# A change to a kernel

A Trainium2 kernel in raw Bass. Each change is traced through the code before it is run; then its result is given, and at the end why.

## The inputs

From the reference program:

~~~python
kernel_name = 'mk_flamingo_gated_d1_seqx_r4_21a56a'
~~~

The reference program's inputs, by name, type and shape:

~~~text
x: float32 [2, 1024, 256]
ctx_1024: float32 [2, 77, 256]
g_xattn: float32 [1]
g_ffn: float32 [1]
L0_xattn_Wq: float32 [256, 1024]
L0_xattn_Wkv: float32 [256, 2048]
L0_xattn_Wo: float32 [1024, 256]
L0_xattn_null_kv: float32 [2, 64]
L0_xattn_q_scale: float32 [64]
L0_xattn_k_scale: float32 [64]
L0_xattn_ln_in_g: float32 [256]
L0_xattn_ln_in_b: float32 [256]
L0_xattn_ln_ctx_g: float32 [256]
L0_xattn_ln_ctx_b: float32 [256]
L0_xattn_ln_out_g: float32 [256]
L0_xattn_ln_out_b: float32 [256]
L0_ffn_Wm: float32 [3072, 256]
L0_ffn_Wp: float32 [256, 3072]
L0_ffn_Wc1: float32 [64, 256]
L0_ffn_Wc2: float32 [3072, 64]
~~~

## The kernel

This version passes the check below. Parts that the changes do not touch are left out, as marked.

~~~python
from contextlib import ExitStack
import concourse.bass as bass
from concourse import mybir
F32 = mybir.dt.float32
F32R = mybir.dt.float32r
I32 = mybir.dt.int32
ALU = mybir.AluOpType
ACT = mybir.ActivationFunctionType
AX = mybir.AxisListType
P = 128
HEADS, HD = 16, 64
SCALE = 8.0
LN_EPS = 1e-5
NORM_EPS = 1e-12
R = 0.7
RSQRT_GUESS = float(0x5F3759DF)
SPREAD = 64
class Chain:
    def __init__(self, eng, sem):
        self.eng, self.sem, self.n = eng, sem, 0
    def put(self, instruction):
        self.n += 1
        instruction.then_inc(self.sem, 1)
    def do(self, instruction):
        self.put(instruction)
        self.eng.wait_ge(self.sem, self.n)
def rsqrt(dve, do, y, v, t):
    yi = y.bitcast(I32)
    do(dve.tensor_scalar(yi, v.bitcast(I32), 1, None, ALU.arith_shift_right))
    do(dve.tensor_scalar(yi, yi, -1.0, RSQRT_GUESS, ALU.mult, ALU.add))
    for _ in range(3):
        do(dve.tensor_tensor(t, y, y, ALU.mult))
        do(dve.scalar_tensor_tensor(t, t, -0.5, v, ALU.mult, ALU.mult))
        do(dve.scalar_tensor_tensor(y, t, 1.5, y, ALU.add, ALU.mult))
def flamingo_block(nc, x, ctx_in, g_xattn, g_ffn, Wq, Wkv, Wo, null_kv, q_scale, k_scale,
                   ln_in_g, ln_in_b, ln_ctx_g, ln_ctx_b, ln_out_g, ln_out_b,
                   WmT, WpT, Wc1T, Wc2T, WqT, out):
    B, N, D = x.shape
    J = ctx_in.shape[1]
    KEYS = J + 1
    PACK = HEADS * KEYS
    KT = (PACK + P - 1) // P
    PAIRS = HEADS // 2
    INNER = HEADS * HD
    TILES = B * N // P
    TPB = TILES // B
    CT = 4
    CW = CT * P
    CH = TILES // CT
    CPB = CH // B
    DK = D // P
# ... lines 52 to 67 left out
    with es:
        def sem(name):
            return es.enter_context(nc.semaphore(name))
# ... lines 71 to 89 left out
        part_i = place("part_i", [P, 1], I32)
        flag = place("flag", [1, 1], I32)
        G = place("G", [P, D], F32)
        TB = place("TB", [P, D], F32)
# ... lines 94 to 97 left out
        rows = place("rows", [7, D], F32, o_rows)
# ... lines 99 to 107 left out
        AB = DK * PACK * 4
# ... lines 109 to 117 left out
        Wqh = place("Wqh", [P, DK, INNER], F32R)
        Wql = place("Wql", [P, DK, INNER], F32R)
        o_end = top[0]
        o_sq = top[0]
        sq_a = place("sq_a", [P, INNER], F32)
# ... lines 123 to 134 left out
        sq = (sq_a, place("sq_b", [P, INNER], F32))
        wq_raw = place("wq_raw", [P, DK, INNER], F32, o_vw)
        Wkv_s = place("Wkv_s", [P, DK, 2 * INNER], F32, o_vw + 8192)
        wqT = place("wqT", [P, PAIRS, D], F32, o_vw + 3 * 8192)
        ksq = place("ksq", [KEYS, B, INNER], F32, o_vw + 4 * 8192)
        kn = place("kn", [KEYS, B, INNER], F32, o_a)
        cT = place("cT", [P, DK, B * J], F32, o_a + 2 * AB)
        cx = place("cx", [J, B, D], F32, o_a + 2 * AB + 2048)
        cz = place("cz", [J, B, D], F32, o_a + 2 * AB + 4096)
# ... lines 144 to 174 left out
        ps = es.enter_context(nc.psum_tensor("ps", [P, 8, 512], F32))
# ... lines 176 to 181 left out
        def cuts(t):
            return [slice(0, P), slice(P, D)] if t == TILES - 1 else [slice(0, D)]
# ... lines 184 to 187 left out
        def cols(name, n):
            col[name] = slice(used[0], used[0] + n)
# ... lines 190 to 193 left out
        gates = cols("gates", 2)
        tg = cols("tg", 2)
        par = cols("par", 14)
        in_gb = par.rearrange("p (k a) -> p a k", k=DK)[:, 0:2, :]
        cx_gb = par.rearrange("p (k a) -> p a k", k=DK)[:, 2:4, :]
# ... lines 199 to 202 left out
        mv_x = cols("mv_x", 2 * (TILES - CT)).rearrange("p (k s) -> p k s", k=TILES - CT)
        vr_x = cols("vr_x", 2 * (TILES - CT)).rearrange("p (s k) -> p s k", s=2)
        rs_all = cols("rs_all", B + TILES)
        nb_all = cols("nb_all", B + TILES)
        rs_x, nb_x = rs_all[:, B:], nb_all[:, B:]
# ... lines 208 to 237 left out
        TOK = CH * CW
        gx = later("gx", [P, DK, TOK])
# ... lines 240 to 247 left out
        gidx_i = later("gidx_i", [P, FULL], I32)
        gfid = later("gfid", [P, FTF])
        gfid_i = later("gfid_i", [P, FTF], I32)
        gones = later("gones", [P, P])
        gr = later("gr", [HID, B, P])
        gmask = later("gmask", [P, 4, B, FTF])
        g_act, g_hist, g_new, g_comb = (gmask[:, a].rearrange("p b j -> p (b j)") for a in range(4))
        gdiff = later("gdiff", [P, B * FTF])
        gck = later("gck", [P, FTF])
        grank = later("grank", [P, 2, FTF])
        gs = later("gs", [P, 32])
        gout = later("gout", [P, 2, CT, D])
        x_in = [sem(f"x_in{g}") for g in range(len(XG))]
        gate_in, wq_in, wk_in, wv_in, wo_in, wqT_in, ctx_dma, par_in, nullk_in, wm_in, wc_in = map(
            sem, ("gate_in", "wq_in", "wk_in", "wv_in", "wo_in", "wqT_in", "ctx_dma", "par_in", "nullk_in", "wm_in",
                  "wc_in"))
        y_out = [sem(f"y_out{c}") for c in range(CH)]
        y_last = sem("y_last")
        consts = sem("consts")
        zeroed = sem("zeroed")
        pool_chain, dve_chain, act_chain = sem("pool_chain"), sem("dve_chain"), sem("act_chain")
# ... lines 269 to 274 stand in the diff
            sem, ("pe_q", "squared", "ss_ready", "rq_max", "rq_guess", "rq_ready"))
        pe_scores, scaled, exped, den_ready, normed = map(
            sem, ("pe_scores", "scaled", "exped", "den_ready", "normed"))
        pe_pT, p_hi, p_lo = sem("pe_pT"), sem("p_hi"), sem("p_lo")
        pe_vw, o_copied, o_added, u_ready, x1_ready = map(sem, ("pe_vw", "o_copied", "o_added", "u_ready", "x1_ready"))
        var_ready, rs_guess, rs_ready = sem("var_ready"), sem("rs_guess"), sem("rs_ready")
        out_in = sem("out_in")
        gb_in, qk_ready, kss_ready, kr_guess = map(sem, ("gb_in", "qk_ready", "kss_ready", "kr_guess"))
        filled, pe_par, z_first = sem("filled"), sem("pe_par"), sem("z_first")
        wm_hi, wm_lo, wp_hi, wp_lo = map(sem, ("wm_hi", "wm_lo", "wp_hi", "wp_lo"))
        zf_ready, pe_cT, xc_hi, xc_lo = map(sem, ("zf_ready", "pe_cT", "xc_hi", "xc_lo"))
        pe_h, h_hi, h_lo, pe_y, y_ready = map(sem, ("pe_h", "h_hi", "h_lo", "pe_y", "y_ready"))
        y_scaled, y_added = sem("y_scaled"), sem("y_added")
        cz_ready, pe_czT, cT_ready, pe_k, k_copied, k_squared, khat_ready = map(
            sem, ("cz_ready", "pe_czT", "cT_ready", "pe_k", "k_copied", "k_squared", "khat_ready"))
        pe_kT, kb_put, pe_a, a_hi, a_lo = map(sem, ("pe_kT", "kb_put", "pe_a", "a_hi", "a_lo"))
        pe_v, vb_ready, nullv_put, pe_vwp, vw_hi, vw_lo = map(
            sem, ("pe_v", "vb_ready", "nullv_put", "pe_vwp", "vw_hi", "vw_lo"))
        search_pe, search_dve, ck_copied, flag_ready, wc_cut = map(
            sem, ("search_pe", "search_dve", "ck_copied", "flag_ready", "wc_cut"))
        g_w, g_h, g_relu, g_y, g_add, g_small, g_pe, g_copy, g_iota, g_out, g_sum, g_z, g_turn = map(
            sem, ("g_w", "g_h", "g_relu", "g_y", "g_add", "g_small", "g_pe", "g_copy", "g_iota", "g_out", "g_sum",
                  "g_z", "g_turn"))
        G_PE = 1 + 2 * B + 1
        G_SMALL = 2 + B + 3
        held = sem("held")
# ... lines 301 to 307 stand in the diff
        A_BANK = (7, 5, 6, 4, 7, 5, 6, 4, 7, 5, 6, 4)
        VWJ = [(b, m) for b in range(B) for m in range(0, KT, 2)]
        VW_BANK = [(2, 3)[n % 2] for n in range(len(VWJ))]
        QP = [(0, 1), (2, 3), (2, 3)] + [(0, 1)] * (TILES - 3)
        KTB = ((6, 4), (0, 1))
# ... lines 313 to 320 left out
        def kb_block(b, g, s):
            return KB[HD * s:HD * s + HD, b, 4 * g:4 * g + 4, KEYS * s:KEYS * s + KEYS]
        def kt_block(b, g, half):
            return ps[half, KTB[b][g], 0:4 * KEYS].rearrange("p (i j) -> p i j", i=4)
        block = es.enter_context(nc.Block())
        def general_dve(dve):
# ... lines 327 to 339 left out
            for t in range(TILES):
# ... lines 341 to 343 left out
                dve.tensor_copy(gx[:, :, P * t:P * t + P], ps[:, t % 2, 0:D].rearrange("p (k n) -> p k n", k=DK)).then_inc(g_z, 1)
# ... lines 345 to 352 left out
            with dve.Fori(0, 3) as s:
                at = [2]
                def do(ins):
                    at[0] += 1
                    ins.then_inc(g_sum, 1)
                    dve.wait_ge(g_sum, s * K + at[0])
                do(dve.memset(gn[:, :, :], 0.0))
                dve.memset(gs[:, 30:31], 0.0)
                with dve.Fori(0, FTF) as j:
                    n0 = CH * (s * FTF + j)
                    for c in range(CH):
# ... lines 364 to 366 left out
                        src = ps[:, 4 + 2 * (c % 2):6 + 2 * (c % 2), :]
                        dve.tensor_tensor(dst, dst, src, ALU.add).then_inc(g_add, 1)
# ... lines 369 to 372 left out
                for b in range(B):
                    do(dve.tensor_scalar(gr[:, b, :], ps[0:HID, 7, b:b + 1].to_broadcast([HID, P]), 0.0, None,
# ... lines 375 to 402 left out
                do(dve.scalar_tensor_tensor(gx[:, :, :], gx[:, :, :], done, gn[:, :, :], ALU.mult, ALU.add))
# ... lines 404 to 411 left out
            for t in range(TILES):
# ... lines 413 to 415 left out
                dve.scalar_tensor_tensor(gout[:, t // CT % 2, t % CT, :], ps[:, t % 2, 0:D], tg[:, 1:2],
                                         resid[:, t, :], ALU.mult, ALU.add).then_inc(g_out, 1)
        @block.sync
        def _(sp):
            def x_load(g):
# ... lines 421 to 434 stand in the diff
            sp.dma_start(wqT[:, :, :], WqT.rearrange("(i p) n -> p i n", p=P)).then_inc(wqT_in, 16)
            sp.dma_start(Wo_s[:, :, :], Wo.rearrange("(i p) n -> p i n", p=P)).then_inc(wo_in, 16)
            with nc.allow_non_contiguous_dma(reason="rows of parameters"):
                sp.dma_start(G[:, :], ln_out_g.partition_broadcast(P)).then_inc(out_in, 16)
                sp.dma_start(TB[:, :], ln_out_b.partition_broadcast(P)).then_inc(out_in, 16)
                for a in range(2):
                    sp.dma_start(w_c1[:, :, HID * a:HID * a + HID],
                                 Wc1T.rearrange("(k p) h -> p k h", p=P)).then_inc(wc_in, 16)
            x_load(2)
            x_load(3)
            sp.wait_ge(pe_vwp, len(VWJ))
            sp.dma_start(wp_raw[:, :, :], wp_v[:, 0:FT, :]).then_inc(wm_in, 16)
            sp.dma_start(wm_raw[:, :, :], wm_v[:, :, 0:ITER]).then_inc(wm_in, 16)
            sp.wait_ge(pe_vw, TILES)
            for a in range(2):
                sp.dma_start(w_c2[HID * a:HID * a + HID, :], Wc2T).then_inc(wc_in, 16)
            for c in range(CH - 1):
                sp.wait_ge(y_ready, min(CT * c + CT, 9))
                if c == 2:
                    sp.wait_ge(y_added, 3)
                sp.dma_start(ot[c], yo[:, c % 2, :, :]).then_inc(y_out[c], 16)
            c = CH - 1
            for k0, k1, n, done in ((0, CT - 1, 6, y_out[c]), (CT - 1, CT, 8, y_last)):
                sp.wait_ge(y_added, n)
                sp.dma_start(ot[c][:, k0:k1, :], yo[:, c % 2, k0:k1, :]).then_inc(done, 16)
            sp.wait_ge(flag_ready, 1)
            go = sp.value_load(flag[0:1, 0:1])
            with sp.If(go > 0):
                with sp.Fori(0, 3) as s:
                    with sp.Fori(0, FTF) as j:
                        sp.wait_ge(g_y, CH * (s * FTF + j) + CH)
                        sp.dma_start(gwm[:, :, :], wm_v[:, :, bass.ds(j * P, P)]).then_inc(g_w, 16)
                        sp.dma_start(gwp[:, :], WpT[bass.ds(j * P, P), :]).then_inc(g_w, 16)
                for c in range(CH):
                    sp.wait_ge(g_out, CT * c + CT)
                    sp.dma_start(ot[c], gout[:, c % 2, :, :]).then_inc(g_out2[c], 16)
                for c in range(CH):
                    sp.wait_ge(g_out2[c], 16)
            with sp.Else():
                sp.nop()
            sp.wait_ge(y_last, 16)
            for c in range(CH):
                sp.wait_ge(y_out[c], 16)
        @block.gpsimd
        def _(pool):
# ... lines 480 to 483 left out
            with nc.allow_non_contiguous_dma(reason="the null key for every head"):
                for b in range(B):
                    pool.dma_start(kn[J:KEYS, b, :].rearrange("o (h d) -> o h d", h=HEADS),
                                   null_kv[0:1, :].unsqueeze(1).to_broadcast([1, HEADS, HD])).then_inc(nullk_in, 16)
# ... lines 488 to 491 left out
            def xn_low(c):
                pool.wait_ge(xn_full, DK * c + DK)
# ... lines 494 to 496 left out
            def normalise(t):
                pool.wait_ge(den_ready, t + 1)
                pool.tensor_tensor(
                    E[:, t % 2, 0:PACK].rearrange("p (h j) -> p h j", h=HEADS),
                    E[:, t % 2, 0:PACK].rearrange("p (h j) -> p h j", h=HEADS),
                    rden[:, t % 2, :].unsqueeze(2).to_broadcast([P, HEADS, KEYS]),
                    ALU.mult).then_inc(normed, 1)
            def add_attention(s):
# ... lines 505 to 507 left out
                do(pool.tensor_tensor(u[:, s % 2, :], u[:, s % 2, :], G[:, :], ALU.mult))
                do(pool.tensor_tensor(u[:, s % 2, :], u[:, s % 2, :], TB[:, :], ALU.add))
                pool.tensor_tensor(resid[:, s, :], resid[:, s, :], u[:, s % 2, :],
                                   ALU.add).then_inc(x1_ready, 1)
            def quarters(n):
                return [slice(n // 4 * i, n // 4 * i + n // 4) for i in range(4)]
# ... lines 514 to 524 left out
            xn_low(0)
            pool.memset(VB[:, PAIRS - 2:, :, :], 0.0).then_inc(zeroed, 1)
            xn_low(1)
            do(pool.memset(ones_b[:, :], 0.0))
            for s in range(2):
                do(pool.memset(ones_b[HD * s:HD * s + HD, HD * s:HD * s + HD], 1.0))
# ... lines 531 to 546 stand in the diff
                    wp_low(0)
                    wp_low(1)
                if t in TURN:
                    xn_low(TURN[t])
                normalise(t)
                add_attention(t - 2)
            for t in range(TILES, TILES + 2):
                add_attention(t - 2)
            pool.wait_ge(wc_in, 16 * 4)
            thirds = [slice(ITER * n, ITER * n + ITER) for n in range(3)]
# ... lines 557 to 562 left out
            for t in range(9, TILES):
                for n, cut in enumerate(cuts(t)):
# ... lines 565 to 568 left out
            go = pool.value_load(flag[0:1, 0:1])
            with pool.If(go > 0):
                pool.iota(gidx_i[:, :], pattern=[[1, FULL]], base=0, channel_multiplier=0).then_inc(g_iota, 1)
                pool.iota(gfid_i[:, :], pattern=[[P, FTF]], base=0, channel_multiplier=1).then_inc(g_iota, 1)
                pool.wait_ge(g_iota, 3)
            with pool.Else():
# ... lines 575 to 588 stand in the diff
                    act.wait_ge(pe_xT, 2)
                for t in range(CT * g + k0, CT * g + k1):
                    act.activation(z[:, t % CT, :], resid[:, t, :], ACT.Identity, scale=rs_x[:, t:t + 1],
# ... lines 592 to 611 stand in the diff
            def squared_keys(b):
                act.wait_ge(k_copied, 2 * b + 2)
                act.wait_ge(nullk_in, 16 * B)
                act.activation(ksq[:, b, :], kn[:, b, :], ACT.Square).then_inc(k_squared, 1)
            def key_norms():
                act.wait_ge(kss_ready, 1)
                chain[0] += 1
                act.activation(krt, kss, ACT.Ln).then_inc(act_chain, 1)
                act.wait_ge(act_chain, chain[0])
                act.activation(krk, krt, ACT.Exp, scale=-0.5).then_inc(kr_guess, 1)
            def values(g):
# ... lines 623 to 625 left out
                src = ps[:, VBK[g], 0:n * B * J].rearrange("p (i b j) -> p i b j", i=n, b=B)
                for s in range(2):
                    half = slice(HD * s, HD * s + HD)
                    at = P + KEYS * s
                    act.activation(VB[half, i0:i0 + n, :, at:at + J], src[half, :, :, :], ACT.Copy).then_inc(vb_ready, 1)
            def key_blocks(b):
                act.wait_ge(zeroed, 1)
                act.wait_ge(qk_ready, 1)
                for g in range(2):
                    act.wait_ge(pe_kT, PAIRS * b + 4 * g + 4)
                    for s in range(2):
                        half = slice(HD * s, HD * s + HD)
                        act.activation(kb_block(b, g, s), kt_block(b, g, half), ACT.Copy,
                                       scale=qk[half, :]).then_inc(kb_put, 1)
# ... lines 640 to 650 left out
            def xn_high(c):
                act.wait_ge(xn_full, DK * c + DK)
                act.activation(xnh[c][:, :, :], xf[:, :, :], ACT.Copy).then_inc(xn_hi, 1)
            def squares(i):
# ... lines 655 to 657 left out
                b0 = QP[i][0]
                act.activation(sq[i % 2][:, :], ps[:, b0:b0 + 2, :].rearrange("p b n -> p (b n)"),
                               ACT.Square).then_inc(squared, 1)
            def query_norms(r):
                t0, t1 = RG[r]
                act.wait_ge(rq_max, r + 1)
                act.activation(rqt[:, 0:HEADS * (t1 - t0)], ss[:, HEADS * t0:HEADS * t1], ACT.Ln).then_inc(act_chain, 1)
                chain[0] += 1
                act.wait_ge(act_chain, chain[0])
                act.activation(rq[:, HEADS * t0:HEADS * t1], rqt[:, 0:HEADS * (t1 - t0)], ACT.Exp,
                               scale=-0.5).then_inc(rq_guess, 1)
            def row_norms(t):
                (n0, n1), par = norms(t), t % 2
                act.wait_ge(var_ready, t - 1)
                act.activation(rt_n[:, par, n0:n1], var_n[:, par, n0:n1], ACT.Ln).then_inc(act_chain, 1)
                chain[0] += 1
                act.wait_ge(act_chain, chain[0])
                act.activation(rs_n[:, t, n0:n1], rt_n[:, par, n0:n1], ACT.Exp, scale=-0.5).then_inc(rs_guess, 1)
            def exps(t):
                act.wait_ge(scaled, 3 * t + 3)
                act.activation(E[:, t % 2, 0:PACK], E[:, t % 2, 0:PACK], ACT.Exp).then_inc(exped, 1)
# ... lines 679 to 683 left out
            def norm_out(s):
# ... lines 685 to 691 left out
                act.activation(u[:, par, :], ob[:, par, :], ACT.Identity, scale=rs_n[:, t, 1:2],
                               bias=nb_n[:, t, 1:2]).then_inc(u_ready, 1)
            def norm_x(c):
                act.wait_ge(nbx_ready, 2)
                act.wait_ge(pe_xT, c - 1)
                for s in range(QT * c, QT * c + QT):
                    act.activation(z[:, s % CT, :], resid[:, s, :], ACT.Identity, scale=rs_x[:, s:s + 1],
                                   bias=nb_x[:, s:s + 1]).then_inc(z_more, 1)
# ... lines 700 to 708 left out
            def ffn_in(f, k0=0, k1=CT):
# ... lines 710 to 714 left out
                for k in range(k0, k1):
                    s = CT * f + k
                    act.activation(z[:, k, :], resid[:, s, :], ACT.Identity, scale=rs_f[:, s:s + 1],
                                   bias=nb_f[:, s:s + 1]).then_inc(zf_ready, 1)
# ... lines 719 to 725 left out
                act.activation(hh[f][:, j, :], ps[:, hidden_bank(n), :], ACT.Relu,
                               accum_out=hs[:, j, f:f + 1]).then_inc(h_hi, 1)
            def wm_high(h):
                act.wait_ge(wm_in, 32)
                act.wait_ge(pe_scores, 3 * 4)
                act.activation(Wmh[:, h, :], wm_raw[:, h, :], ACT.Copy).then_inc(wm_hi, 1)
# ... lines 732 to 750 stand in the diff
            squares(1)
            key_blocks(0)
            key_blocks(1)
# ... lines 754 to 759 stand in the diff
            values_out(0)
            first_z(1, 2, 4)
            for n in range(4, 7):
                a_high(n)
            values_out(1)
            a_high(7)
            xn_high(2)
# ... lines 767 to 770 left out
            xn_high(3)
# ... lines 772 to 775 left out
            squares(4)
            for n in range(5, 7):
                values_out(n)
            squares(5)
            norm_x(4)
# ... lines 781 to 786 stand in the diff
            squares(7)
            for t in range(1, TILES):
                n = {9: 0, 10: 4, 13: 8, 14: 12}.get(t)
                probs_high(t - 1, 0)
                probs_high(t - 1, 1)
# ... lines 792 to 803 left out
                if t in TURN:
                    xn_high(TURN[t])
# ... lines 806 to 856 left out
            for n, bank in enumerate((0, 5, 3)):
# ... lines 858 to 860 left out
            act.wait_ge(tanh_done, 1)
            for t in range(9, TILES):
# ... lines 863 to 865 left out
                for cut in cuts(t):
                    act.activation(yo[:, t // CT % 2, t % CT, cut], ps[:, y_bank(t), cut], ACT.Copy,
                                   scale=tg[:, 1:2]).then_inc(y_scaled, 1)
            act.wait_ge(flag_ready, 1)
            go = act.value_load(flag[0:1, 0:1])
            with act.If(go > 0):
                with act.Fori(0, 3) as s:
                    with act.Fori(0, FTF) as j:
                        for c in range(CH):
# ... lines 875 to 877 left out
                            act.activation(ghm[:, c, :], ps[:, c, :], ACT.Relu,
                                           scale=gmask[:, 0, c // CPB, bass.ds(j, 1)]).then_inc(g_relu, 1)
# ... lines 880 to 886 left out
        def _(dve):
            chain = Chain(dve, dve_chain)
            do, put = chain.do, chain.put
            def parameters():
                dve.wait_ge(pe_par, 1)
# ... lines 892 to 909 stand in the diff
                    put(dve.bn_stats(st_x[:, B + k, :], resid[:, k, :]))
            def first_norm():
                dve.wait_ge(dve_chain, chain.n)
# ... lines 913 to 919 stand in the diff
            def later_stats(g):
                t0, t1 = XG[g]
                dve.wait_ge(x_in[g], 16)
                for t in range(t0, t1):
                    put(dve.bn_stats(st_x[:, t - CT, :], resid[:, t, :]))
            def later_norm():
                n = TILES - CT
                dve.wait_ge(dve_chain, chain.n)
# ... lines 928 to 934 stand in the diff
                dve.wait_ge(pe_xT, c + 1)
                if c:
                    dve.wait_ge(xn_hi, c)
                    dve.wait_ge(xn_lo, c)
                for k in range(DK):
                    dve.tensor_scalar(xf[:, k, :], ps[:, XB[c], QW * k:QW * k + QW], in_gb[:, 0, k:k + 1],
                                      in_gb[:, 1, k:k + 1], ALU.mult, ALU.add).then_inc(xn_full, 1)
            def sum_squares(i):
                dve.wait_ge(squared, i + 1)
                dve.tensor_reduce(ss[:, HEADS * i:HEADS * i + HEADS], sq[i % 2][:, :].rearrange("p (h d) -> p h d", d=HD),
# ... lines 945 to 950 left out
            def query_norms(r):
                t0, t1 = RG[r]
                dve.wait_ge(rq_guess, r + 1)
                v, y, tt = ss[:, HEADS * t0:HEADS * t1], rq[:, HEADS * t0:HEADS * t1], rqt[:, 0:HEADS * (t1 - t0)]
                do(dve.tensor_tensor(tt, y, y, ALU.mult))
                do(dve.scalar_tensor_tensor(tt, tt, -0.5, v, ALU.mult, ALU.mult))
                dve.scalar_tensor_tensor(y, tt, 1.5, y, ALU.add, ALU.mult).then_inc(rq_ready, 1)
            def scale_scores(t, g):
                h0, n = SG[g]
                if g == 0:
                    dve.wait_ge(rq_ready, [i for i, (a, b) in enumerate(RG) if a <= t < b][0] + 1)
# ... lines 962 to 965 left out
                dve.tensor_tensor(
                    E[:, t % 2, KEYS * h0:KEYS * (h0 + n)].rearrange("p (h j) -> p h j", h=n),
                    ps[:, BS[g], 0:KEYS * n].rearrange("p (h j) -> p h j", h=n),
                    r.unsqueeze(2).to_broadcast([P, n, KEYS]), ALU.mult).then_inc(scaled, 1)
# ... lines 970 to 988 left out
            def variances(t):
                n0, n1 = norms(t)
                par = t % 2
                dve.tensor_scalar(var_n[:, par, n0:n1], mv_n[:, par, n0:n1, 1], LN_EPS, None,
                                  ALU.add).then_inc(var_ready, 1)
            def inverse_roots(t):
                n0, n1 = norms(t)
                par = t % 2
                y, v, tt = rs_n[:, t, n0:n1], var_n[:, par, n0:n1], rt_n[:, par, n0:n1]
                dve.wait_ge(rs_guess, t - 1)
                do(dve.tensor_tensor(tt, y, y, ALU.mult))
                do(dve.scalar_tensor_tensor(tt, tt, -0.5, v, ALU.mult, ALU.mult))
                do(dve.scalar_tensor_tensor(y, tt, 1.5, y, ALU.add, ALU.mult))
# ... lines 1002 to 1017 left out
            def null_values():
                dve.wait_ge(zeroed, 1 + PAIRS // 2)
                for s in range(2):
                    half = slice(HD * s, HD * s + HD)
                    at = P + KEYS * s + J
                    dve.tensor_copy(VB[half, :, :, at:at + 1].rearrange("p i b o -> p (i b) o"),
                                    nv[half, :].unsqueeze(1).to_broadcast([HD, PAIRS * B, 1])).then_inc(nullv_put, 1)
            def key_sums(b):
                dve.wait_ge(k_squared, b + 1)
                do(dve.tensor_reduce(
                    krt[:, HEADS * b:HEADS * b + HEADS], ksq[:, b, :].rearrange("p (h d) -> p h d", d=HD),
                    AX.X, ALU.add))
                if b == B - 1:
                    dve.tensor_scalar(kss, krt, NORM_EPS * NORM_EPS, None, ALU.max).then_inc(kss_ready, 1)
            def scale_keys():
# ... lines 1033 to 1036 left out
                for b in range(B):
                    kv = kn[:, b, :].rearrange("p (h d) -> p h d", d=HD)
                    dve.tensor_tensor(kv, kv, krk[:, HEADS * b:HEADS * b + HEADS].unsqueeze(2).to_broadcast(
                        [KEYS, HEADS, HD]), ALU.mult).then_inc(khat_ready, 1)
# ... lines 1041 to 1056 left out
            def add_ffn(t):
# ... lines 1058 to 1061 left out
                dve.scalar_tensor_tensor(yo[:, f % 2, k, :], ps[:, y_bank(t), 0:D], tg[:, 1:2],
                                         resid[:, t, :], ALU.mult, ALU.add).then_inc(y_ready, 1)
            def partition_ids():
                pid, thr = srch[:, 3:4], srch[:, 4:5]
                dve.memset(onec, 1.0).then_inc(filled, 1)
                dve.wait_ge(g_iota, 1)
                do(dve.tensor_copy(pid, part_i[:, :]))
                do(dve.tensor_scalar(thr, pid, SPREAD - 0.5, -float(SPREAD), ALU.is_gt, ALU.mult))
# ... lines 1070 to 1087 stand in the diff
            later_stats(2)
            null_values()
            sum_squares(1)
            later_stats(3)
            later_norm()
# ... lines 1093 to 1208 left out
            r_wide = r.unsqueeze(2).to_broadcast([P, B, SPREAD])
# ... lines 1210 to 1237 left out
            do(dve.tensor_scalar(need[0:1], ps[0:1, BC[1], 1:2], -float(FULL), float(FULL * B), ALU.mult, ALU.add))
# ... lines 1239 to 1246 left out
        def _(pe):
# ... lines 1248 to 1251 left out
            def turn_x(c):
# ... lines 1253 to 1256 left out
                if c == 1:
                    pe.wait_ge(qk_ready, 1)
# ... lines 1259 to 1269 left out
            def queries(i, halves=(0, 1)):
                c, k0 = i // QT, P * (i % QT)
                if 0 in halves:
# ... lines 1273 to 1277 left out
                    elif i == 1:
                        pe.wait_ge(k_copied, 4)
# ... lines 1280 to 1283 left out
                    elif i == 4:
                        pe.wait_ge(xn_full, DK * 4)
                    else:
                        pe.wait_ge(squared, i)
                if 1 in halves and i in (8, 10, 12):
                    pe.wait_ge(xn_full, DK * (6 + (i - 8) // 2))
                for n in halves:
                    for k in range(DK):
                        w = slice(512 * n, 512 * n + 512)
                        mm = three(ps[:, QP[i][n], :], xnh[c][:, k, k0:k0 + P], xnl[c][:, k, k0:k0 + P],
                                   Wqh[:, k, w], Wql[:, k, w], k == 0, k == DK - 1)
                if 1 in halves:
# ... lines 1296 to 1315 stand in the diff
                    mm.then_inc(pe_k, 1)
            def values():
# ... lines 1318 to 1326 stand in the diff
                            mm = pe.matmul(ps[:, VBK[g], B * J * i:B * J * i + B * J], Wkv_s[:, k, at:at + P],
                                           cT[:, k, :], start=k == 0, stop=k == DK - 1)
                    mm.then_inc(pe_v, 1)
            def key_turns(b):
                pe.wait_ge(khat_ready, b + 1)
# ... lines 1332 to 1342 stand in the diff
                b, k, g = AJ[n]
                i0, ni = VG[g]
                if n == 0:
# ... lines 1346 to 1353 stand in the diff
                    at = PAIRW * (i - i0)
                    mm = pe.matmul(ps[:, A_BANK[n], at:at + PAIRW], wqT[:, i, P * k:P * k + P], KB[:, b, i, :],
                                   start=True, stop=True)
                mm.then_inc(pe_a, 1)
            def values_times_wo(n):
                b, m = VWJ[n]
                if n == 0:
                    pe.wait_ge(vb_ready, 2 * len(VG))
                    pe.wait_ge(nullv_put, 2)
                    pe.wait_ge(wo_in, 16)
# ... lines 1364 to 1374 left out
            def scores(t, g):
# ... lines 1376 to 1382 left out
                w = slice(KEYS * h0, KEYS * (h0 + n))
# ... lines 1384 to 1401 left out
            def turn_probs(s, g):
# ... lines 1403 to 1405 left out
                if g == 0:
                    pe.wait_ge(normed, s + 1)
                    if s == 0:
                        pe.wait_ge(zeroed, 2 + PAIRS // 2)
                        pe.wait_ge(xn_full, DK * 5)
                    for f, after in enumerate((8, 12)):
# ... lines 1412 to 1432 left out
            def hidden_tile(n):
# ... lines 1434 to 1447 left out
                for k in range(DK):
                    w = slice(P * j, P * j + P)
# ... lines 1450 to 1452 left out
            def project(t, halves=(0, 1)):
                f, k = t // CT, t % CT
                if 0 not in halves:
# ... lines 1456 to 1460 left out
                if 0 not in halves:
# ... lines 1462 to 1472 left out
                for j in range(FT // 2 * halves[0], FT // 2 * (halves[-1] + 1)):
                    if t >= 8:
                        pe.wait_ge(h_lo, FT * f + j + 1)
                    w = slice(P * k, P * k + P)
                    mm = three(ps[:, y_bank(t), 0:D], hh[f][:, j, w], hl[f][:, j, w],
                               Wph[:, j, :], Wpl[:, j, :], j == 0, j == FT - 1)
                if 1 in halves:
                    mm.then_inc(pe_y, 1)
            def keep_busy(n):
# ... lines 1482 to 1495 stand in the diff
            queries(1)
            key_turns(0)
            key_turns(1)
            queries(2)
            for n in range(3):
# ... lines 1501 to 1579 left out
            def candidates():
                pe.wait_ge(search_dve, 3)
                pe.wait_ge(wc_cut, 3)
                for j, bank in enumerate((0, 1, 5, 6, 3, 4)):
                    w = slice(512 * j, 512 * j + 512)
# ... lines 1585 to 1601 left out
            pe.wait_ge(wc_in, 16 * 4)
# ... lines 1603 to 1620 left out
            with pe.If(go > 0):
# ... lines 1622 to 1626 left out
                with pe.Fori(0, 3) as s:
                    pe.wait_ge(g_small, s * G_SMALL + 1)
                    pe.sem_inc(held, 1)
                    with pe.Fori(0, FTF) as j:
# ... lines 1631 to 1633 left out
                        for c in range(CH):
                            for k in range(DK):
                                mm = pe.matmul(ps[:, c, :], gwm[:, k, :], gx[:, k, CW * c:CW * c + CW],
# ... lines 1637 to 1666 left out
                for t in range(TILES):
                    if t >= 2:
                        pe.wait_ge(g_out, t - 1)
                    for k in range(DK):
                        mm = pe.transpose(ps[:, t % 2, P * k:P * k + P], gx[:, k, P * t:P * t + P], ident[:, :])
# ... lines 1672 to 1700 left out
~~~

## The check

Each version is built for the chip and then run in the instruction-level simulator with its race detector on. The run must end, and the outputs must be finite and agree with the reference within bounds. A version can fail by a data race, a semaphore race, a deadlock, NaN or inf, wrong values, a read of memory that it has not written, or a refusal by the build. The simulator fills memory that was never written with NaN and refuses most reads of bytes that still belong to an earlier tile.

## Change 1, to the kernel above

~~~diff
--- before.py
+++ after.py
@@ -269,6 +269,7 @@
         tanh_done, g_done = sem("tanh_done"), sem("g_done")
         wq_hi, wq_lo = sem("wq_hi"), sem("wq_lo")
         nbc_ready = sem("nbc_ready")
+        lv_ready, lr_guess = sem("lv_ready"), sem("lr_guess")
         nbx_ready, z_ready, z_more, pe_xT, xn_full, xn_hi, xn_lo = map(
             sem, ("nbx_ready", "z_ready", "z_more", "pe_xT", "xn_full", "xn_hi", "xn_lo"))
         pe_q, squared, ss_ready, rq_max, rq_guess, rq_ready = map(
@@ -301,7 +302,7 @@
         g_out2 = [sem(f"g_out{c}") for c in range(CH)]
         SG = [(0, 6), (6, 5), (11, 5)]
         VG = [(0, 3), (3, 3), (6, 2)]
-        VBK = (4, 7, 5)
+        VBK = (5, 6, 4)
         PG = [(k0, min(k0 + 4, KT)) for k0 in range(0, KT, 4)]
         AG = len(VG)
         AJ = [(b, k, g) for b in range(B) for k in range(DK) for g in range(AG)]
@@ -421,14 +422,15 @@
                 t0, t1 = XG[g]
                 sp.dma_start(resid[:, t0:t1, :], xt[:, t0:t1, :]).then_inc(x_in[g], 16)
             sp.dma_start(cx[:, :, :], ctx_in.rearrange("b j d -> j b d")).then_inc(ctx_dma, 16)
+            twice = [(4, q_scale.rearrange("(o n) -> o n", o=1)), (5, k_scale.rearrange("(o n) -> o n", o=1)),
+                     (6, null_kv[1:2, :])]
+            for a, src in twice:
+                sp.dma_start(rows[a:a + 1, 0:P].rearrange("o (s n) -> o s n", s=2),
+                             src.unsqueeze(1).to_broadcast([1, 2, HD])).then_inc(par_in, 16)
+            wkv_v = Wkv.rearrange("(k p) n -> p k n", p=P)
+            sp.dma_start(Wkv_s[:, :, 0:512], wkv_v[:, :, 0:512]).then_inc(wk_in, 16)
             x_load(0)
-            for s in range(2):
-                half = slice(HD * s, HD * s + HD)
-                sp.dma_start(rows[4:5, half], q_scale.rearrange("(o n) -> o n", o=1)).then_inc(par_in, 16)
-                sp.dma_start(rows[5:6, half], k_scale.rearrange("(o n) -> o n", o=1)).then_inc(par_in, 16)
-                sp.dma_start(rows[6:7, half], null_kv[1:2, :]).then_inc(par_in, 16)
-            wkv_v = Wkv.rearrange("(k p) n -> p k n", p=P)
-            sp.dma_start(Wkv_s[:, :, 0:INNER], wkv_v[:, :, 0:INNER]).then_inc(wk_in, 16)
+            sp.dma_start(Wkv_s[:, :, 512:INNER], wkv_v[:, :, 512:INNER]).then_inc(wk_in, 16)
             sp.dma_start(wq_raw[:, :, :], Wq.rearrange("(k p) n -> p k n", p=P)).then_inc(wq_in, 16)
             sp.dma_start(Wkv_s[:, :, INNER:], wkv_v[:, :, INNER:]).then_inc(wv_in, 16)
             x_load(1)
@@ -531,16 +533,19 @@
             pool.iota(part_i[:, :], pattern=[[0, 1]], base=0, channel_multiplier=1).then_inc(g_iota, 1)
             xn_low(2)
             xn_low(3)
-            pool.wait_ge(tanh_done, 1)
-            pool.wait_ge(out_in, 16 * 2)
-            gx = tg[:, 0:1]
-            pool.tensor_scalar(G[:, :], G[:, :], gx, None, ALU.mult).then_inc(g_done, 1)
-            pool.tensor_scalar(TB[:, :], TB[:, :], gx, None, ALU.mult).then_inc(g_done, 1)
-            pool.wait_ge(g_done, 2)
             pool.wait_ge(pe_vwp, len(VWJ))
             pool.memset(E[:, :, PACK:], 0.0).then_inc(zeroed, 1)
             xn_low(4)
+            def gated_parameters():
+                pool.wait_ge(tanh_done, 1)
+                pool.wait_ge(out_in, 16 * 2)
+                gx = tg[:, 0:1]
+                pool.tensor_scalar(G[:, :], G[:, :], gx, None, ALU.mult).then_inc(g_done, 1)
+                pool.tensor_scalar(TB[:, :], TB[:, :], gx, None, ALU.mult).then_inc(g_done, 1)
+                pool.wait_ge(g_done, 2)
             for t in range(TILES):
+                if t == 1:
+                    gated_parameters()
                 if t in (6, 7):
                     wm_low(t - 6)
                 if t == 10:
@@ -575,14 +580,28 @@
                 pool.nop()
         @block.scalar
         def _(act):
+            for a, src in enumerate((ln_in_g, ln_in_b, ln_ctx_g, ln_ctx_b)):
+                act.dma_start(rows[a:a + 1, :], src.rearrange("(o n) -> o n", o=1)).then_inc(gb_in, 16)
             act.dma_start(gates[:, 0:1], g_xattn.partition_broadcast(P)).then_inc(gate_in, 16)
             act.dma_start(gates[:, 1:2], g_ffn.partition_broadcast(P)).then_inc(gate_in, 16)
-            for a, src in enumerate((ln_in_g, ln_in_b, ln_ctx_g, ln_ctx_b)):
-                act.dma_start(rows[a:a + 1, :], src.rearrange("(o n) -> o n", o=1)).then_inc(gb_in, 16)
-            act.wait_ge(gate_in, 16 * 2)
-            act.activation(tg, gates, ACT.Tanh).then_inc(tanh_done, 1)
             act.preload_act_table_set("natural_log_exp_and_others")
             chain = [0]
+            def tanh_of_gates():
+                act.wait_ge(gate_in, 16 * 2)
+                act.activation(tg, gates, ACT.Tanh).then_inc(tanh_done, 1)
+                act.preload_act_table_set("natural_log_exp_and_others")
+            def root_guess(n, y, v, tt):
+                act.wait_ge(lv_ready, n + 1)
+                act.activation(tt, v, ACT.Ln).then_inc(act_chain, 1)
+                chain[0] += 1
+                act.wait_ge(act_chain, chain[0])
+                act.activation(y, tt, ACT.Exp, scale=-0.5).then_inc(lr_guess, 1)
+            def context_norm():
+                root_guess(0, rs_all[0:J, 0:B], vr_x[0:J, 0, 0:B], vr_x[0:J, 1, 0:B])
+            def first_norm():
+                root_guess(1, rs_all[:, B:B + CT], vr_x[:, 0, B:B + CT], vr_x[:, 1, B:B + CT])
+            def later_norm():
+                root_guess(2, rs_x[:, CT:], vr_x[:, 0, :], vr_x[:, 1, :])
             def first_z(g, k0=0, k1=CT):
                 act.wait_ge(nbx_ready, g + 1)
                 if g:
@@ -592,20 +611,18 @@
                                    bias=nb_x[:, t:t + 1]).then_inc(z_first, 1)
             def context():
                 act.wait_ge(nbc_ready, 1)
-                for b in range(B):
-                    act.activation(cz[:, b, :], cx[:, b, :], ACT.Identity, scale=rs_all[0:J, b:b + 1],
-                                   bias=nb_all[0:J, b:b + 1]).then_inc(cz_ready, 1)
+                act.activation(cz[:, 0, :], cx[:, 0, :], ACT.Identity, scale=rs_all[0:J, 0:1],
+                               bias=nb_all[0:J, 0:1]).then_inc(cz_ready, 1)
             def context_turned():
                 act.wait_ge(qk_ready, 1)
                 act.wait_ge(pe_czT, 1)
-                for k in range(DK):
-                    act.activation(cT[:, k, :], ps[:, 5, B * J * k:B * J * k + B * J], ACT.Identity,
-                                   scale=cx_gb[:, 0, k:k + 1], bias=cx_gb[:, 1, k:k + 1]).then_inc(cT_ready, 1)
+                act.activation(cT[:, 0, :], ps[:, 5, 0:B * J], ACT.Identity,
+                               scale=cx_gb[:, 0, 0:1], bias=cx_gb[:, 1, 0:1]).then_inc(cT_ready, 1)
             def wq_high(k):
                 act.wait_ge(wq_in, 16)
                 act.activation(Wqh[:, k, :], wq_raw[:, k, :], ACT.Copy).then_inc(wq_hi, 1)
-            def keys(b):
-                for n in range(2):
+            def keys(b, halves=(0, 1)):
+                for n in halves:
                     act.wait_ge(pe_k, 2 * b + n + 1)
                     act.activation(kn[0:J, b, 512 * n:512 * n + 512], ps[0:J, KBK[b][n], :],
                                    ACT.Copy).then_inc(k_copied, 1)
@@ -732,19 +749,23 @@
             def wp_high(h):
                 act.wait_ge(pe_q, TILES)
                 act.activation(Wph[:, 4 * h:4 * h + 4, :], wp_raw[:, 4 * h:4 * h + 4, :], ACT.Copy).then_inc(wp_hi, 1)
+            context_norm()
             context()
             context_turned()
-            first_z(0)
+            keys(0, (0,))
+            first_norm()
+            first_z(0, 0, 2)
+            keys(0, (1,))
+            first_z(0, 2, 4)
+            squared_keys(0)
             wq_high(0)
             xn_high(0)
             wq_high(1)
-            keys(0)
-            squared_keys(0)
-            xn_high(1)
             keys(1)
             squared_keys(1)
             values(0)
             key_norms()
+            xn_high(1)
             values(1)
             squares(0)
             values(2)
@@ -754,6 +775,7 @@
             squares(2)
             for n in range(3):
                 a_high(n)
+            later_norm()
             first_z(1, 0, 2)
             squares(3)
             a_high(3)
@@ -781,6 +803,7 @@
             for n in range(7, 10):
                 values_out(n)
             squares(6)
+            tanh_of_gates()
             exps(0)
             xn_high(4)
             norm_x(5)
@@ -892,18 +915,31 @@
                 do(dve.tensor_copy(par[:, 0:11], ps[:, 7, 0:11]))
                 dve.tensor_scalar(qk, sc2[:, 0:1], sc2[:, 1:2], SCALE, ALU.mult, ALU.mult).then_inc(qk_ready, 1)
             def variances_in(b0, n):
-                do(dve.tensor_scalar(vr_x[:, 0, b0:b0 + n], mv_x[:, b0:b0 + n, 1], 1.0 + LN_EPS, LN_EPS * LN_EPS,
-                                     ALU.mult, ALU.add))
+                dve.tensor_scalar(vr_x[:, 0, b0:b0 + n], mv_x[:, b0:b0 + n, 1], 1.0 + LN_EPS, LN_EPS * LN_EPS,
+                                  ALU.mult, ALU.add).then_inc(lv_ready, 1)
+            def refine(n, y, v, tt):
+                dve.wait_ge(lr_guess, n + 1)
+                do(dve.tensor_tensor(tt, y, y, ALU.mult))
+                do(dve.scalar_tensor_tensor(tt, tt, -0.5, v, ALU.mult, ALU.mult))
+                do(dve.scalar_tensor_tensor(y, tt, 1.5, y, ALU.add, ALU.mult))
             def context_norm():
                 dve.wait_ge(ctx_dma, 16)
                 for b in range(B):
                     (put if b < B - 1 else do)(dve.bn_stats(st_x[0:J, b, :], cx[:, b, :]))
                 for b in range(B):
                     (put if b < B - 1 else do)(dve.bn_aggr(mv_x[0:J, b, :], st_x[0:J, b, :]))
-                do(dve.tensor_scalar(vr_x[0:J, 0, 0:B], mv_x[0:J, 0:B, 1], LN_EPS, None, ALU.add))
-                rsqrt(dve, do, rs_all[0:J, 0:B], vr_x[0:J, 0, 0:B], vr_x[0:J, 1, 0:B])
+                dve.tensor_scalar(vr_x[0:J, 0, 0:B], mv_x[0:J, 0:B, 1], LN_EPS, None, ALU.add).then_inc(lv_ready, 1)
+                refine(0, rs_all[0:J, 0:B], vr_x[0:J, 0, 0:B], vr_x[0:J, 1, 0:B])
                 dve.scalar_tensor_tensor(nb_all[0:J, 0:B], mv_x[0:J, 0:B, 0], -1.0, rs_all[0:J, 0:B],
                                          ALU.mult, ALU.mult).then_inc(nbc_ready, 1)
+                dve.wait_ge(nbc_ready, 1)
+                dve.tensor_scalar(cz[:, 1, :], cx[:, 1, :], rs_all[0:J, 1:2], nb_all[0:J, 1:2],
+                                  ALU.mult, ALU.add).then_inc(cz_ready, 1)
+            def context_turned():
+                dve.wait_ge(pe_czT, 1)
+                dve.wait_ge(qk_ready, 1)
+                dve.tensor_scalar(cT[:, 1, :], ps[:, 6, 0:B * J], cx_gb[:, 0, 1:2], cx_gb[:, 1, 1:2],
+                                  ALU.mult, ALU.add).then_inc(cT_ready, 1)
             def first_stats(k0, k1):
                 dve.wait_ge(x_in[0], 16)
                 for k in range(k0, k1):
@@ -913,7 +949,7 @@
                 for k in range(CT):
                     (put if k < CT - 1 else do)(dve.bn_aggr(mv_x[:, B + k, :], st_x[:, B + k, :]))
                 variances_in(B, CT)
-                rsqrt(dve, do, rs_all[:, B:B + CT], vr_x[:, 0, B:B + CT], vr_x[:, 1, B:B + CT])
+                refine(1, rs_all[:, B:B + CT], vr_x[:, 0, B:B + CT], vr_x[:, 1, B:B + CT])
                 dve.scalar_tensor_tensor(nb_all[:, B:B + CT], mv_x[:, B:B + CT, 0], -1.0, rs_all[:, B:B + CT],
                                          ALU.mult, ALU.mult).then_inc(nbx_ready, 1)
                 dve.wait_ge(nbx_ready, 1)
@@ -928,7 +964,7 @@
                 for k in range(n):
                     (put if k < n - 1 else do)(dve.bn_aggr(mv_x[:, k, :], st_x[:, k, :]))
                 variances_in(0, n)
-                rsqrt(dve, do, rs_x[:, CT:], vr_x[:, 0, :], vr_x[:, 1, :])
+                refine(2, rs_x[:, CT:], vr_x[:, 0, :], vr_x[:, 1, :])
                 dve.scalar_tensor_tensor(nb_x[:, CT:], mv_x[:, :, 0], -1.0, rs_x[:, CT:],
                                          ALU.mult, ALU.mult).then_inc(nbx_ready, 1)
             def xn_whole(c):
@@ -1070,18 +1106,18 @@
                 do(dve.tensor_tensor(srch[:, 10:11], pid, thr, ALU.add))
                 do(dve.tensor_scalar(pid, srch[:, 10:11], 1.0, None, ALU.add))
             context_norm()
-            first_stats(0, 2)
             parameters()
-            first_stats(2, CT)
+            context_turned()
+            first_stats(0, CT)
             first_norm()
             xn_whole(0)
+            key_sums(0)
             for h in range(DK):
                 dve.wait_ge(wq_hi, h + 1)
                 dve.tensor_tensor(Wql[:, h, :], wq_raw[:, h, :], Wqh[:, h, :].bitcast(F32),
                                   ALU.subtract).then_inc(wq_lo, 1)
+            key_sums(1)
             xn_whole(1)
-            key_sums(0)
-            key_sums(1)
             scale_keys()
             sum_squares(0)
             later_stats(1)
@@ -1296,20 +1332,20 @@
                     mm.then_inc(pe_q, 1)
             def turn_parameters():
                 pe.wait_ge(gb_in, 16 * 4)
-                pe.wait_ge(par_in, 16 * 6)
+                pe.wait_ge(par_in, 16 * 3)
                 pe.transpose(ps[:, 7, 0:7], rows[0:7, 0:P], ident[0:7, 0:7])
                 pe.transpose(ps[:, 7, 7:11], rows[0:4, P:2 * P], ident[0:4, 0:4]).then_inc(pe_par, 1)
             def context_turn():
                 pe.wait_ge(cz_ready, B)
                 for k in range(DK):
                     for b in range(B):
-                        mm = pe.transpose(ps[:, 5, J * (B * k + b):J * (B * k + b) + J],
+                        mm = pe.transpose(ps[:, 5 + k, J * b:J * b + J],
                                           cz[:, b, P * k:P * k + P], ident[0:J, 0:J])
                 mm.then_inc(pe_czT, 1)
             def keys(b):
                 pe.wait_ge(cT_ready, DK)
-                pe.wait_ge(wk_in, 16)
                 for n in range(2):
+                    pe.wait_ge(wk_in, 16 * n + 16)
                     for k in range(DK):
                         mm = pe.matmul(ps[0:J, KBK[b][n], :], cT[:, k, J * b:J * b + J],
                                        Wkv_s[:, k, 512 * n:512 * n + 512], start=k == 0, stop=k == DK - 1)
@@ -1318,9 +1354,9 @@
                 pe.wait_ge(wv_in, 16)
                 for g, (i0, n) in enumerate(VG):
                     if g < 2:
-                        pe.wait_ge(xn_full, DK * g + DK)
+                        pe.wait_ge(k_copied, g + 1)
                     else:
-                        pe.wait_ge(k_copied, 1)
+                        pe.wait_ge(xn_full, DK)
                     for i in range(n):
                         for k in range(DK):
                             at = INNER + P * (i0 + i)
@@ -1332,11 +1368,11 @@
                 for i in range(PAIRS):
                     if i == 0:
                         if b == 0:
-                            pe.wait_ge(k_copied, 2)
+                            pe.wait_ge(vb_ready, 4)
                         else:
                             pe.wait_ge(squared, 1)
                     elif i == 4 and b == 0:
-                        pe.wait_ge(vb_ready, 2)
+                        pe.wait_ge(vb_ready, 6)
                     pe.transpose(ps[:, KTB[b][i // 4], KEYS * (i % 4):KEYS * (i % 4) + KEYS],
                                  kn[:, b, P * i:P * i + P], ident[0:KEYS, 0:KEYS]).then_inc(pe_kT, 1)
             def wq_times_keys(n):
@@ -1346,8 +1382,8 @@
                     pe.wait_ge(wqT_in, 16)
                 if k == 0 and g == 0:
                     pe.wait_ge(kb_put, 4 * b + 4)
-                if n < 2:
-                    pe.wait_ge(vb_ready, 2 * n + 4)
+                if n == 0:
+                    pe.wait_ge(xn_full, DK * 2)
                 elif n >= 4:
                     pe.wait_ge(a_lo, n - 3)
                 for i in range(i0, i0 + ni):
@@ -1482,14 +1518,14 @@
                 for _ in range(n):
                     pe.transpose(ps[:, 0, 0:P], ident[:, :], ident[:, :])
             pe.wait_ge(consts, 1)
-            keep_busy(36)
+            keep_busy(26)
             turn_parameters()
-            keep_busy(4)
+            keep_busy(2)
             context_turn()
-            keep_busy(4)
+            keep_busy(2)
             keys(0)
+            keys(1)
             turn_x(0)
-            keys(1)
             turn_x(1)
             values()
             queries(0)
~~~

### Trace

1. The hunks, in order.
 - `lv_ready`, `lr_guess` are new semaphores.
 - `VBK` goes from `(4, 7, 5)` to `(5, 6, 4)`.
 - SP queue: three broadcast DMAs into `rows[4..6]` replace six on `par_in`. The load of `Wkv_s[:, :, 0:INNER]` on `wk_in` is cut into 0:512 and 512:INNER, with `x_load(0)` between.
 - Pool: scaling of `G`, `TB` by `tg` moves to the start of t == 1.
 - ACT prologue: gate DMAs after the `rows` DMAs; `Tanh` becomes `tanh_of_gates`; `root_guess` is added.
 - ACT bodies: `context` and `context_turned` keep index 0 only; `keys` takes halves.
 - ACT order: new calls, `later_norm`, `tanh_of_gates` before `exps(0)`.
 - DVE: `rsqrt` calls become `refine`; index 1 of `cz` and `cT` is written here; call order changes.
 - PE: `par_in` 48; context turn into banks 5 and 6; `wk_in` wait per half; new waits in `values`, `key_turns`, `wq_times_keys`; `keys(1)` before `turn_x(0)`.

2. `lv_ready` and `lr_guess`. DVE raises `lv_ready` to 1 (context), 2 (first), 3 (later). ACT waits n+1 = 1, 2, 3, does Ln, waits `act_chain`, then Exp with `.then_inc(lr_guess, 1)`. DVE waits 1, 2, 3 in `refine`. Each later increment on DVE comes only after the previous `lr_guess` wait, so neither count can be met early. Could `vr_x` be overwritten while ACT still reads it? `variances_in(0, n)` runs after `dve.wait_ge(lr_guess, 2)`, when Ln and Exp of both earlier uses are complete. Closed. Dropping `do` on the variance is covered by the same round trip. The `tt` slots stay inside the 12 columns (B+CT = 6 with B = 2, TILES = 16).

3. Rows of parameters. `rows[a:a+1, 0:P]` viewed as [1, 2, 64] takes a [1, 64] source broadcast to [1, 2, 64]: both halves of 128 columns are written. Three DMAs give 48, and `pe.wait_ge(par_in, 16 * 3)` waits for the whole total, which needs every DMA. Closed. `gb_in` at 64 is a total as well.

4. The split of `wk_in`. SP issues
 `sp.dma_start(Wkv_s[:, :, 0:512], wkv_v[:, :, 0:512]).then_inc(wk_in, 16)`, then `x_load(0)`, then
 `sp.dma_start(Wkv_s[:, :, 512:INNER], wkv_v[:, :, 512:INNER]).then_inc(wk_in, 16)`.
 No wait on SP stands between them, so both can be in flight. PE in `keys` does `pe.wait_ge(wk_in, 16 * n + 16)`: for n = 0 the value is 16, for n = 1 it is 32.
 Is 16 reached only by the first DMA? The Trainium skill's DMA page says that a DMA's 16 counts come from separate engines that finish independently, and that when two DMAs in flight share one semaphore, a wait for the first one's count can pass on early counts of the second. It adds that completion is not FIFO per issuing engine. Example: the first DMA has posted 13, the second 3; the semaphore reads 16, and the matmul for n = 0 reads `Wkv_s[:, k, 0:512]` with three engines' share still missing. `x_load(0)` counts on `x_in[0]` and orders nothing.
 Does another wait on PE before it imply that the first half has landed? `cT_ready` descends from `ctx_dma`, `gb_in` and `par_in`; none carries `wk_in`. Nor does anything hold back the second DMA until PE has passed 16. The wait for 16 can therefore be met by different increments. The wait for 32 is a total and is sound.
 `par_in`, `gb_in`, `out_in` and `wc_in`, with several DMAs each, are waited at their full totals, and `wm_high` waits `wm_in` at 32; `x_in` has one per group. This is the one printed partial wait over DMAs that nothing separates.

5. Context across two engines. ACT and DVE each add 1 to `cz_ready`, and PE waits B = 2; likewise `cT_ready` with DK = 2. Both waits are totals. Bank 5 is read by ACT and bank 6 by DVE after `pe_czT`, so no bank is shared. `cz[:, 1]` reads `nb_all` after `dve.wait_ge(nbc_ready, 1)`. `cx_gb` comes from `par`, copied under `do` before `qk_ready`. Closed.

6. Banks of `values`. The lines setting `KBK` and `XB` are left out. The old waits fit `KBK[0]` = (5, 6) and first `XB` entries 4 and 7. With those, new g = 0 (bank 5) waits `k_copied` 1, g = 1 (bank 6) waits 2, g = 2 (bank 4) waits `xn_full` DK. `key_turns(0)` into bank 6 waits `vb_ready` 4, into bank 4 waits 6. `wq_times_keys(0)` in bank 7 waits `xn_full` 4; n = 1 in bank 5 follows the PE's wait for `vb_ready` 6; n = 2, 3 in banks 6, 4 follow `kb_put` 4. Consistent, subject to the unseen lists.

7. Cycles. ACT `first_norm` needs `lv_ready` 2, which needs DVE past `context_turned`, which needs `pe_czT`, already awaited by ACT. ACT `key_norms` needs both `key_sums`, which DVE now runs before `xn_whole(1)`; ACT's `xn_high(1)` follows `key_norms`. `xn_whole(1)` needs `xn_hi` 1, issued on ACT earlier. ACT `later_norm` waits for DVE's third variance, which needs `squared` 2 and x groups loaded without SP waits. No cycle in the printed lines.

8. `Tanh` and the gates. `tanh_of_gates` precedes `exps(0)`, so `tanh_done` is met before Pool passes `normalise(0)`. `gated_parameters` at t = 1 precedes `add_attention(0)` at t = 2; negative s is handled in lines left out. The following preload restores the Ln/Exp set. `gate_in` is awaited at its total, 32.

9. Weighing. The newly split `wk_in` is the one fault found, and it does not depend on unseen lines: a wait for 16 over two unordered DMAs of 16 each. It is met at the first `keys(0)`, early in the kernel. A stale weight read is its consequence, but the fault itself lies in the semaphore's counting, so the detector is expected to name a semaphore race. The bank moves and the Newton refinement look sound.

Verdict before the run: it fails with a semaphore race (chance of passing: 8 in 100).

### Result

The version failed with a semaphore race.

~~~text
SemaphoreRace: PE (I-2635) waits for semaphore $106 wk_in >= 16, which can be met by SP (I-151) (incremented it to 16) and also by SP (I-153) (incremented it to 32): on hardware the wait may pass after either.
~~~

## Trying a fix

Step 4 of the trace found this fault: PE's wait for `wk_in >= 16` can be met by SP's I-151 or I-153, the two split `Wkv_s` loads, nothing separating them. The repair tried here gives each half its own count. A new semaphore keeps the split and adds no stall on SP.

~~~diff
--- before.py
+++ after.py
@@ -271,4 +271,5 @@
         nbc_ready = sem("nbc_ready")
         lv_ready, lr_guess = sem("lv_ready"), sem("lr_guess")
+        wk_rest = sem("wk_rest")
         nbx_ready, z_ready, z_more, pe_xT, xn_full, xn_hi, xn_lo = map(
             sem, ("nbx_ready", "z_ready", "z_more", "pe_xT", "xn_full", "xn_hi", "xn_lo"))
@@ -431,5 +432,5 @@
             sp.dma_start(Wkv_s[:, :, 0:512], wkv_v[:, :, 0:512]).then_inc(wk_in, 16)
             x_load(0)
-            sp.dma_start(Wkv_s[:, :, 512:INNER], wkv_v[:, :, 512:INNER]).then_inc(wk_in, 16)
+            sp.dma_start(Wkv_s[:, :, 512:INNER], wkv_v[:, :, 512:INNER]).then_inc(wk_rest, 16)
             sp.dma_start(wq_raw[:, :, :], Wq.rearrange("(k p) n -> p k n", p=P)).then_inc(wq_in, 16)
             sp.dma_start(Wkv_s[:, :, INNER:], wkv_v[:, :, INNER:]).then_inc(wv_in, 16)
@@ -1346,5 +1347,5 @@
                 pe.wait_ge(cT_ready, DK)
                 for n in range(2):
-                    pe.wait_ge(wk_in, 16 * n + 16)
+                    pe.wait_ge(wk_rest if n else wk_in, 16)
                     for k in range(DK):
                         mm = pe.matmul(ps[0:J, KBK[b][n], :], cT[:, k, J * b:J * b + J],
~~~

Each semaphore now receives one DMA of 16, and PE waits for that full total before it reads the matching half, so no other increment can satisfy either wait. One more semaphore is taken; the message's number 106 suggests room below 256, though the highest number is not shown. A left-out use of `wk_in`, or a fault in the moved banks or the split context that the early race hid, remains possible. A pass is the likelier result. Chance of passing: 82 in 100.

The patched version passed the check.

The pass confirms that `wk_in` and `wk_rest`, each awaited at its one DMA's full 16, remove the race, and that no later fault stops the check; the patched version was not run on a chip. The patch cures the fault. It adds no wait and keeps the split load with `x_load(0)` between, at the price of one more semaphore. No other printed wait over several DMAs needs the same repair.

## Why change 1 failed

The rule that decides the case is that a wait on a semaphore shared by DMAs in flight together proves that the data has landed only at the sum of their increments. The Trainium skill's DMA page has it, and the message applies it. Before the change one DMA carried `wk_in`, so 16 was the total. The result on a chip could be wrong: the n = 0 matmuls could read unlanded `Wkv_s[:, k, 0:512]` (not run).

The trace in hindsight. The forecast of the trace was right. Step 4 decided it, and it holds. Step 6 rested on left-out lines (`KBK`, `XB` were inferred from the old waits), and step 8 left negative s in `add_attention` to unseen lines. The patched version keeps the bank moves, the split between ACT and DVE, the `lv_ready`/`lr_guess` round trip and the call orders, so its pass settles those doubts for the simulator; it settles nothing about the chip.

To carry over. When several DMAs share a semaphore, as after one load is split, check whether any wait asks for less than the sum of their increments while they can be in flight together. Such a wait can be mended by a semaphore per DMA, by waiting for the sum, or by ordering the uncounted DMA after the wait or after the completion of the DMAs that the wait counts.
